# A change to a kernel

A Trainium2 kernel in raw Bass. Each change is traced through the code before it is run; then its result is given, and at the end why.

## The kernel

This version passes the check below. Parts that the changes do not touch are left out, as marked.

~~~python
from contextlib import ExitStack
import concourse.bass as bass
from concourse import mybir
F32 = mybir.dt.float32
F32R = mybir.dt.float32r
BF16 = mybir.dt.bfloat16
I8 = mybir.dt.int8
U8 = mybir.dt.uint8
I32 = mybir.dt.int32
ALU = mybir.AluOpType
ACT = mybir.ActivationFunctionType
AX = mybir.AxisListType
P = 128
# ... lines 14 to 19 left out
NORM_OPS = 13
# ... lines 21 to 23 left out
def positive(value):
    return value > 0 if isinstance(value, int) else True
def build_program(nc, x, ctx_t, ctx_n, row_mask, wq, wk, wv, wo, bo, gate, ffn_up, ffn_b1, ffn_down, ffn_b2,
                  w_int8, w_scale, q_bias, out):
    S, B, D = x.shape
    KT = D // P
    C = ctx_n.shape[1]
    CP = C + C % 2
    JT = 3
    CJ = C // JT
    INNER = wq.shape[2]
    DH = 64
    H = INNER // DH
    HH = H // 2
    PAIRS = HH // 2
    HID = ffn_up.shape[3]
    MT = HID // P
    SCALE = DH ** -0.5
    XSCALE = D ** -0.5
    assert JT * CJ == C and CJ <= P and S <= P and INNER == 2 * 512 and H * S <= 4 * 512
    GB = 4
    NG = B // GB
# ... lines 46 to 52 stand in the diff
        def sem(name):
            return ctx.enter_context(nc.semaphore(name))
# ... lines 55 to 57 left out
        x_all = sb("x_all", [S, B, D])
        ident = sb("ident", [P, P])
        ident_b = sb("ident_b", [P, P], BF16)
        bo_row = sb("bo_row", [S, D])
        xn_t = sb("xn_t", [P, KT, B, S])
        class Norm:
            def __init__(self, name, n):
# ... lines 65 to 67 left out
                self.half = sb(f"{name}_half", [S, n])
# ... lines 69 to 71 left out
                self.step = sem(f"{name}_step")
        norm1, norm2, norm3, norm4 = Norm("norm1", B), Norm("norm2", 1), Norm("norm3", GB), Norm("norm4", B)
        b1_col = sb("b1_col", [P, 3, MT])
        b2_part = sb("b2_part", [P, 3, KT])
        b2_col = sb("b2_col", [P, KT])
        gate_in = sb("gate_in", [P, KT, 2])
        gate_diff = sb("gate_diff", [P, KT])
        gate_rep = sb("gate_rep", [P, KT, P])
        mask_words = sb("mask_words", [S, B // 4], I32)
        mask_u8 = mask_words[:, :].bitcast(U8)
# ... lines 82 to 85 left out
        xn = [sb(f"xn{i}", [S, D])[:, :] for i in range(2)]
        extreme = sb("extreme", [S, 2, B])
        wi_words = sb("wi_words", [P, KT, D // 4], I32)
        wi_raw = wi_words[:, :, :].rearrange("p k n -> p (k n)").bitcast(I8)
        ws_row = sb("ws_row", [S, 2, D])
        qb_row = sb("qb_row", [S, 2, D])
        stage = [sb(f"stage{i}", [P, 2048]) for i in range(2)]
        up_hi, up_lo, down_hi, down_lo = {}, {}, {}, {}
# ... lines 94 to 99 left out
        with ExitStack() as attn:
            wq_sb = sb("wq_sb", [P, KT, INNER], F32, attn)
            wk_hi, wk_lo = (sb(f"wk_{n}", [P, KT, INNER], F32R, attn) for n in ("hi", "lo"))
            wv_hi, wv_lo = (sb(f"wv_{n}", [P, KT, INNER], F32R, attn) for n in ("hi", "lo"))
            ctx_raw = sb("ctx_raw", [P, KT, CP], F32, attn)
            ctx_hi, ctx_lo = (sb(f"ctx_{n}", [P, KT, CP], F32R, attn) for n in ("hi", "lo"))
# ... lines 106 to 108 left out
            wo_sb = sb("wo_sb", [P, H // 2, D], F32, attn)
# ... lines 110 to 115 left out
        ring_more = [sb(f"ring_more{i}", [P, JT * D + KT * CP]) for i in range(2)]
        ring = [stage[0][:, :], stage[1][:, :], ring_more[0][:, :], ring_more[1][:, :]]
        ring_n = [r[0:CJ, 0:JT * D].rearrange("p (j d) -> p j d", j=JT) for r in ring]
        ring_t = [r[:, JT * D:JT * D + KT * CP].rearrange("p (k c) -> p k c", k=KT) for r in ring]
        with ExitStack() as ffn:
            xs_hi, xs_lo = ([sb(f"xs_{n}{e}", [P, KT, GT], F32R, ffn) for e in range(3)] for n in ("hi", "lo"))
            not_one = sb("not_one", [P, GT], F32, ffn)
            hid = [sb(f"hid{i}", [P, GT], F32, ffn) for i in range(2)]
            hid_hi, hid_lo = ([sb(f"hid_{n}{i}", [P, GT], F32R, ffn) for i in range(3)] for n in ("hi", "lo"))
            y_t = sb("y_t", [P, KT, GT], F32, ffn)
            xn_more = sb("xn_more", [P, 2 * D], F32, ffn)
            xn += [xn_more[0:S, i * D:(i + 1) * D] for i in range(2)]
            ffn_weights(EXPERT0, ffn)
            ffn_weights(EXPERT1, ffn)
        spare = [r[:, JT * D + KT * CP:] for r in stage]
# ... lines 131 to 135 left out
        x_biased = sb("x_biased", [S, B, D])
        ratio = [sb(f"ratio{i}", [S, GB * D]) for i in range(2)]
        xi = [sb(f"xi{i}", [S, GB, D], BF16) for i in range(2)]
        xi_t = [sb(f"xi_t{i}", [P, 2 * GB, S], BF16) for i in range(2)]
        wi = sb("wi", [P, KT, D], BF16)
# ... lines 141 to 144 left out
        ratio_scale = sb("ratio_scale", [S, B])
        ratio_shift = sb("ratio_shift", [S, B])
# ... lines 147 to 152 stand in the diff
        weights_hi = sem("weights_hi")
        weights_split = sem("weights_split")
        ctx_loaded = sem("ctx_loaded")
        ctx_rounded = sem("ctx_rounded")
# ... lines 157 to 161 left out
        xn_t_ready = [sem(f"xn_t_ready{i}") for i in range(3)]
# ... lines 163 to 221 left out
        Q_UNIT, K_UNIT, V_UNIT = 0, 1, 5
        WO_STEP = 4
# ... lines 224 to 230 stand in the diff
        def attention_banks(j, tail):
            return (bank[2 + j % 2], bank[4 + j % 2], bank[6 + j % 2]) if tail else (bank[5], bank[6], bank[7])
# ... lines 233 to 236 left out
        def split_unit(first, project, u, c, s):
            if s == 0:
                return None if first and c == 0 else (u, HH - 1, c)
# ... lines 240 to 266 stand in the diff
                    here, there = slice(DH * e, DH * e + DH), slice(DH - DH * e, 2 * DH - DH * e)
                    eng.dma_start(q_parts[c][there, e].bitcast(F32), q_parts[c][here, e].bitcast(F32)) \
                       .then_inc(q_doubled, 16)
            def batch(b):
                double_q(2 * b + 1, 1)
                double_q(2 * b + 2, 0)
# ... lines 273 to 295 stand in the diff
            with eng.Fori(1, B // 4) as q:
# ... lines 297 to 301 left out
            for i in range(NG):
                for j in range(2):
                    eng.wait_ge(result_ready, 2 * i + j + 1)
                    b = GB * i + 2 * j
                    eng.dma_start(out[:, b:b + 2, :], result[i][:, 2 * D * j:2 * D * j + 2 * D]
# ... lines 307 to 309 left out
        def _(eng):
            eng.memset(ctx_raw[:, :, C:CP], 0.0).then_inc(consts, 1)
# ... lines 312 to 314 left out
            eng.affine_select(out=ident[:, :], in_=ident[:, :], compare_op=ALU.not_equal, fill=1.0, base=0,
                              pattern=[[-1, P]], channel_multiplier=1).then_inc(consts, 1)
            eng.affine_select(out=ident_b[:, :], in_=ident_b[:, :], compare_op=ALU.not_equal, fill=1.0, base=0,
                              pattern=[[-1, P]], channel_multiplier=1).then_inc(consts, 1)
            def add_bo(b):
                eng.wait_ge(xn_ready[0], b + 1)
                eng.tensor_tensor(x_all[:, b, :], x_all[:, b, :], bo_row[:, :], ALU.add).then_inc(bo_added, 1)
            def batch(b, last=False):
                for c, u, project, _ in halves(b, last):
                    for s in range(HH):
                        g, r = HH * u + s, s % 4
                        if s == 4 and c == 1 and not last:
                            add_bo(b + 1)
# ... lines 328 to 334 stand in the diff
                batch(b)
            batch(B - 1, last=True)
            def add_bias(i):
                for j in range(2):
                    b = GB * i + 2 * j
                    eng.tensor_tensor(x_biased[:, b:b + 2, :], x_all[:, b:b + 2, :], qb_row[:, :, :], ALU.add) \
# ... lines 341 to 349 left out
            for i in range(NG):
                for j in range(2):
                    eng.wait_ge(scaled_ready, 2 * i + j + 1)
                    eng.wait_ge(bias_added, 2 * i + j + 1)
                    half = result[i][:, 2 * D * j:2 * D * j + 2 * D]
                    eng.tensor_tensor(half, half, x_biased[:, GB * i + 2 * j:GB * i + 2 * j + 2, :]
# ... lines 356 to 379 stand in the diff
                   .then_inc(xn_t_ready[which], 1)
            def unit(f, k, cf):
                eng.wait_ge(proj_ready[k % 2], unit_count(f, k))
                if k == Q_UNIT:
                    ps = bank[0][:, 0:PAIRS * S].rearrange("p (a s) -> p a s", a=PAIRS)
                    for e in range(2):
                        rows = slice(DH * e, DH * e + DH)
                        q = eng.activation(q_parts[cf][rows, e, 0], ps[rows], ACT.Copy, scale=SCALE)
                    q.then_inc(hi_ready, 1)
                elif k < V_UNIT:
                    for e in range(2):
                        rows = slice(DH * e, DH * e + DH)
                        o = eng.activation(k_stack[cf][rows, 2 * (k - K_UNIT) + e, :], bank[k % 2][rows, 0:CP],
                                           ACT.Copy)
                    o.then_inc(hi_ready, 1)
                else:
                    eng.activation(v_sb[cf][:, k - V_UNIT, :], bank[k % 2][0:CJ, :], ACT.Copy) \
                       .then_inc(proj_used[k % 2], 1)
            def heads_out(u, c):
                eng.wait_ge(heads_ready, HH * (u + 1))
                eng.activation(heads_t[:, :, :],
                               heads_bank[c][:, 0:PAIRS * S].rearrange("p (a s) -> p a s", a=PAIRS), ACT.Copy) \
                   .then_inc(heads_t_ready, 1)
            def probs_out(g):
                eng.wait_ge(turned_ready, g + 1)
                eng.activation(probs_t[1][:, :, :], bank[5][0:CJ, 0:JT * S].rearrange("p (j s) -> p j s", j=JT),
                               ACT.Copy).then_inc(probs_t_ready[1], 1)
            def batch(b, first=False, last=False):
                for c, u, project, _ in halves(b, last):
                    for s in range(HH):
# ... lines 410 to 412 left out
                        if leaving:
                            unit(*leaving)
# ... lines 415 to 421 left out
                        eng.activation(probs[r][:, :], bank[2 + s % 2][0:S, 0:C], ACT.Exp,
                                       bias=neg_max[:, r:r + 1], accum_out=row_sum[:, r:r + 1]) \
# ... lines 424 to 434 stand in the diff
                batch(b)
# ... lines 436 to 438 left out
            def group_out(g):
                for i in range(2):
                    eng.wait_ge(xn_turned[2], 2 * g + i + 1)
                    for j in range(2):
                        o = eng.activation(xn_t[:, :, GB * g + 2 * i + j, :],
                                           bank[6 + i][:, j * KT * S:(j + 1) * KT * S]
                                           .rearrange("p (k s) -> p k s", k=KT), ACT.Copy)
                    o.then_inc(xn_t_ready[2], 1)
            def query(t, j):
                eng.activation(xq_t[j % 2], xn_t[:, :, t, :], ACT.Copy, scale=XSCALE).then_inc(query_ready, 1)
# ... lines 449 to 459 left out
            def attn_out(t, j, tail=False):
                eng.wait_ge(p2_turned, t + 1)
                eng.activation(attn_t[j % 2], attention_banks(j, tail)[1][0:CJ, 0:JT * S]
                               .rearrange("p (j s) -> p j s", j=JT), ACT.Copy).then_inc(p2_t_ready, 1)
            def relus(g, first=False):
                t0 = GB * (g - 1)
                for n in range(STAGES):
                    e, m = divmod(n, MT)
                    if not first:
# ... lines 469 to 474 left out
                        if n == ATTEND_STAGES[0] - 1:
                            eng.wait_ge(xn_t_ready[2], 2 * g)
                    eng.wait_ge(up_ready, STAGES * g + n + 1)
                    if positive(STAGES * g + n - 1):
# ... lines 479 to 484 stand in the diff
                        for j in attending(n, 1):
# ... lines 486 to 501 left out
            eng.wait_ge(xn_t_ready[2], 2 * NG)
# ... lines 503 to 512 left out
            def ratios(i):
                if i >= 2:
                    eng.wait_ge(clip_ready, i - 1)
                for j in range(GB):
                    b = GB * i + j
                    o = eng.activation(ratio[i % 2][:, j * D:(j + 1) * D], x_all[:, b, :], ACT.Identity,
                                       scale=ratio_scale[:, b:b + 1], bias=ratio_shift[:, b:b + 1])
                o.then_inc(ratio_ready, 1)
            def xi_out(i):
# ... lines 522 to 524 left out
                eng.activation(xi_t[i % 2][:, :, :], bank_b[i % 2][:, 0:2 * GB * S]
                               .rearrange("p (a s) -> p a s", a=2 * GB), ACT.Copy).then_inc(xi_t_ready, 1)
# ... lines 527 to 529 left out
                if i >= 1:
                    xi_out(i - 1)
# ... lines 532 to 551 stand in the diff
            def norm_stats(norm, j, b):
                eng.bn_stats(norm.stats[:, j, :], x_all[:, b, :]).then_inc(norm.step, 1)
            def norm_moments(norm, j):
                eng.bn_aggr(norm.moments[:, j, :], norm.stats[:, j, :]).then_inc(norm.step, 1)
            def norm_op(norm, base, i, cols):
                var, half, term, bits, rstd = (t[:, cols] for t in (norm.var, norm.half, norm.term, norm.bits,
                                                                    norm.rstd))
                if i != 1:
                    eng.wait_ge(norm.step, base + i)
                if i == 0:
                    o = eng.tensor_scalar(var, norm.moments[:, cols, 1], LN_EPS, None, ALU.add)
                elif i == 1:
                    o = eng.tensor_scalar(half, norm.moments[:, cols, 1], LN_EPS, -0.5, ALU.add, ALU.mult)
                elif i == 2:
                    o = eng.tensor_scalar(bits, var.bitcast(I32), 1, None, ALU.arith_shift_right)
                elif i == 3:
                    o = eng.tensor_scalar(bits, bits, -1.0, RSQRT_MAGIC, ALU.mult, ALU.add)
                elif i % 3 == 1:
                    o = eng.tensor_tensor(term, rstd, rstd, ALU.mult)
                elif i % 3 == 2:
                    o = eng.tensor_tensor(term, term, half, ALU.mult)
                else:
                    o = eng.scalar_tensor_tensor(out=rstd, in0=term, scalar=1.5, in1=rstd, op0=ALU.add, op1=ALU.mult)
                o.then_inc(norm.step, 1)
            def norm_batches(norm, base, first, n):
                for b in range(first, first + n):
                    norm_stats(norm, b, b)
                eng.wait_ge(norm.step, base + n)
                for b in range(first, first + n):
                    norm_moments(norm, b)
                for i in range(NORM_OPS):
                    norm_op(norm, base + 2 * n, i, slice(first, first + n))
                eng.wait_ge(norm.step, base + 2 * n + NORM_OPS)
            def normalise(which, norm, b, j, dest):
                return eng.tensor_scalar(dest, x_all[:, b, :], norm.moments[:, j, 0:1],
# ... lines 587 to 596 stand in the diff
                    ps = bank[0][:, 0:PAIRS * S].rearrange("p (a s) -> p a s", a=PAIRS)
                    for e in range(2):
                        rows = slice(DH * e, DH * e + DH)
                        q = eng.scalar_tensor_tensor(out=q_parts[cf][rows, e, 1], in0=ps[rows], scalar=SCALE,
                                                     in1=q_parts[cf][rows, e, 0].bitcast(F32),
                                                     op0=ALU.mult, op1=ALU.subtract)
                    q.then_inc(proj_used[0], 1)
                else:
                    for e in range(2):
                        here, there = slice(DH * e, DH * e + DH), slice(DH - DH * e, 2 * DH - DH * e)
                        h = 2 * (k - K_UNIT) + e
                        o = eng.tensor_tensor(k_stack[cf][there, h, :], bank[k % 2][here, 0:CP],
                                              k_stack[cf][here, h, :].bitcast(F32), ALU.subtract)
                    o.then_inc(proj_used[k % 2], 1)
# ... lines 611 to 617 left out
            def x_update(b, u, c):
                eng.wait_ge(wo_ready, u + 1)
                eng.tensor_tensor(x_all[:, b, :], x_all[:, b, :], heads_bank[c][0:S, 0:D], ALU.add) \
                   .then_inc(x_added, 1)
            def split_shared(g):
                src = xn_t[:, :, bass.ds(GB * g, GB), :].rearrange("p k b s -> p k (b s)")
                eng.tensor_copy(xs_hi[SHARED][:, :, :], src).then_inc(xs_step, 1)
                eng.wait_ge(xs_step, 3 * g + 1)
                eng.tensor_tensor(xs_lo[SHARED][:, :, :], src, xs_hi[SHARED][:, :, :].bitcast(F32), ALU.subtract) \
                   .then_inc(xs_ready, 1)
            def choose_experts(g):
                eng.wait_ge(gate_ready, g + 1)
                eng.tensor_scalar(not_one[:, :], (bank[1] if isinstance(g, int) and g == 0 else bank[5])[:, 0:GT], 0.0, None, ALU.is_le).then_inc(not_one_ready, 1)
            def batch(b, first=False, last=False):
                for c, u, project, bf in halves(b, last):
                    for s in range(HH):
# ... lines 634 to 643 left out
                        if leaving and leaving[1] < V_UNIT:
                            unit_lo(*leaving)
# ... lines 646 to 648 left out
                        if s == WO_STEP + 1 and not (first and c == 0):
                            eng.wait_ge(bo_added, b if c == 0 else b + 1)
# ... lines 651 to 658 stand in the diff
                            split_shared(0)
                        if last and c == 1 and s == 4:
# ... lines 661 to 663 left out
            def norm2_waits(b, c, s):
                if (c, s) == (0, WO_STEP + 2):
                    eng.wait_ge(x_added, 2 * b + 2)
                if (c, s) == (0, WO_STEP + 3):
                    eng.wait_ge(norm2.step, (2 + NORM_OPS) * b + 1)
            def norm2_steps(b, c, s):
                base = (2 + NORM_OPS) * b
                if (c, s) == (0, WO_STEP + 2):
                    norm_stats(norm2, 0, b)
                if (c, s) == (0, WO_STEP + 3):
                    norm_moments(norm2, 0)
                if c == 1 and s <= 4:
                    for i in range(3 * s, min(3 * s + 3, NORM_OPS)):
                        norm_op(norm2, base + 2, i, slice(0, 1))
# ... lines 678 to 693 stand in the diff
            eng.tensor_tensor(b2_col[:, :], b2_col[:, :], b2_part[:, 2, :], ALU.add).then_inc(gate_step, 1)
            eng.tensor_copy(gate_rep[:, :, :], gate_diff[:, :].rearrange("p (k a) -> p k a", a=1)
                            .broadcast_to([P, KT, P])).then_inc(gate_step, 1)
            eng.tensor_scalar(mask_bias[:, :], mask_u8, 1.0, NEG_BIG, ALU.subtract, ALU.mult).then_inc(mask_ready, 1)
# ... lines 698 to 701 left out
            def finish_attention(n):
                base = (2 + NORM_OPS) * (B - 1)
                if n == SUM_STAGE:
                    x_update(B - 1, 2 * B - 1, 1)
                    eng.wait_ge(x_added, 2 * B)
                    norm_stats(norm2, 0, B - 1)
                    eng.wait_ge(norm2.step, base + 1)
                    norm_moments(norm2, 0)
                if NORM2_STAGE <= n < NORM2_STAGE + 3:
                    i = 5 * (n - NORM2_STAGE)
                    for i in range(i, min(i + 5, NORM_OPS)):
                        norm_op(norm2, base + 2, i, slice(0, 1))
                if n == NORM2_STAGE + 3:
                    eng.wait_ge(norm2.step, base + 2 + NORM_OPS)
# ... lines 716 to 724 left out
            def mask_expert1(g):
                eng.wait_ge(xs_ready, 3 * g + 2)
                for part in (xs_hi, xs_lo):
                    o = eng.tensor_tensor(part[EXPERT1][:, :, :], part[SHARED][:, :, :].bitcast(F32),
                                          part[EXPERT0][:, :, :].bitcast(F32), ALU.subtract)
# ... lines 730 to 737 left out
            def update(t, j, tail=False):
                eng.wait_ge(mix_ready, t + 1)
                eng.wait_ge(rcp2_ready, t + 1)
                eng.scalar_tensor_tensor(out=x_all[:, t, :], in0=attention_banks(j, tail)[2][0:S, 0:D],
                                         scalar=row_rcp[:, j:j + 1], in1=x_all[:, t, :],
                                         op0=ALU.mult, op1=ALU.add).then_inc(x2_added, 1)
            def last_stats(t):
                norm_stats(norm4, t, t)
                for e, op in enumerate((ALU.max, ALU.min)):
                    eng.tensor_reduce(extreme[:, e, bass.ds(t, 1)], x_all[:, t, :], AX.X, op).then_inc(extreme_step, 1)
            def hidden(g, first=False, last=False):
                t0 = GB * (g - 1)
                for n in range(STAGES):
# ... lines 751 to 761 left out
                    eng.tensor_tensor(hid_lo[n % 3][:, :], hid[n % 2][:, :], hid_hi[n % 3][:, :].bitcast(F32),
                                      ALU.subtract).then_inc(hid_ready, 1)
                    if first:
# ... lines 765 to 774 stand in the diff
                        norm3_steps(g - 1, n)
                        for j in attending(n, 4):
                            eng.wait_ge(x2_added, t0 + j + 1)
                            last_stats(t0 + j)
# ... lines 779 to 789 stand in the diff
                if n == STATS_STAGE:
                    eng.wait_ge(y_added, 2 * g + 2)
                if n == MOMENTS_STAGE:
                    eng.wait_ge(norm3.step, (2 * GB + NORM_OPS) * g + GB)
            def norm3_steps(g, n):
                base = (2 * GB + NORM_OPS) * g
                if n == STATS_STAGE:
                    for j in range(GB):
                        norm_stats(norm3, j, GB * g + j)
                if n == MOMENTS_STAGE:
                    for j in range(GB):
                        norm_moments(norm3, j)
                if RSTD_STAGE <= n < NORMAL_STAGE:
                    for i in range(5 * (n - RSTD_STAGE), min(5 * (n - RSTD_STAGE) + 5, NORM_OPS)):
                        norm_op(norm3, base + 2 * GB, i, slice(0, GB))
                if n == NORMAL_STAGE:
                    eng.wait_ge(norm3.step, base + 2 * GB + NORM_OPS)
# ... lines 807 to 823 left out
            eng.wait_ge(norm4.step, t0)
# ... lines 825 to 839 left out
            eng.wait_ge(norm4.step, t0 + B)
            for b in range(t0, B):
                norm_moments(norm4, b)
            eng.wait_ge(norm4.step, 2 * B)
# ... lines 844 to 849 left out
            eng.wait_ge(norm4.step, 2 * B + NORM_OPS)
# ... lines 851 to 868 left out
            def quantise(i):
# ... lines 870 to 875 left out
                eng.tensor_scalar(xi[i % 2][:, :, :].rearrange("s g d -> s (g d)"), ratio[i % 2][:, :],
                                  ROUND_MAGIC, ROUND_MAGIC, ALU.add, ALU.subtract).then_inc(clip_ready, 1)
# ... lines 878 to 891 left out
        def _(eng):
# ... lines 893 to 897 left out
            def unit(f, k, cf, bf):
                if positive(unit_count(f, k) - 1):
                    eng.wait_ge(proj_used[k % 2], unit_count(f, k) - 1)
                if k == Q_UNIT:
                    if cf == 0:
                        eng.wait_ge(xn_t_ready[0], bf + 1)
                    for p in range(PAIRS):
                        for kt in range(KT):
                            col = (PAIRS * cf + p) * P
                            m = eng.matmul(bank[0][:, p * S:(p + 1) * S], wq_sb[:, kt, col:col + P],
                                           xn_t[:, kt, bf, :], start=(kt == 0), stop=(kt == KT - 1))
                else:
                    if k == K_UNIT and cf == 0:
                        eng.wait_ge(ctx_split, bf + 1)
                    n = 0
                    for kt in range(KT):
                        if k < V_UNIT:
                            col = (PAIRS * cf + k - K_UNIT) * P
                            w = [t[:, kt, col:col + P] for t in (wk_hi, wk_lo)]
                            a = [t[:, kt, :] for t in (ctx_hi, ctx_lo)]
                            dest = bank[k % 2][:, 0:CP]
                        else:
                            row = (k - V_UNIT) * CJ
                            w = [t[:, kt, row:row + CJ] for t in (ctx_hi, ctx_lo)]
                            a = [t[:, kt, 512 * cf:512 * cf + 512] for t in (wv_hi, wv_lo)]
                            dest = bank[k % 2][0:CJ, :]
                        for wp, ap in split_products((w, a)):
                            m = eng.matmul(dest, wp, ap, start=(n == 0), stop=(n == 3 * KT - 1))
                            n += 1
                m.then_inc(proj_ready[k % 2], 1)
            def scores(g, u, c, s):
                if s == 0:
                    eng.wait_ge(q_doubled, 32 * (u + 1))
                if s % 2 == 0:
                    eng.wait_ge(proj_used[(K_UNIT + s // 2) % 2], unit_count(u, K_UNIT + s // 2))
# ... lines 933 to 944 left out
            def mix_values(g, u, c, s, tokens_turned=None):
                if s == 0:
                    for k in range(V_UNIT, 8):
# ... lines 948 to 950 left out
                    if c == 0 and positive(u - 2):
                        eng.wait_ge(xn_t_ready[1], tokens_turned)
                    if c == 1:
                        eng.wait_ge(xn_t_ready[0], tokens_turned)
                eng.wait_ge(probs_t_ready[s % 2], HH // 2 * u + s // 2 + 1)
                rows = slice(DH * (s % 2), DH * (s % 2) + DH)
# ... lines 957 to 959 left out
                                   start=(j == 0), stop=(j == JT - 1))
# ... lines 961 to 966 stand in the diff
                m.then_inc(wo_ready, 1)
            def gate_difference(g):
                for k in range(KT):
                    m = eng.matmul((bank[1] if isinstance(g, int) and g == 0 else bank[5])[:, 0:GT], gate_rep[:, k, :],
# ... lines 971 to 973 left out
            def batch(b, first=False, last=False):
                for c, u, project, bf in halves(b, last):
                    for s in range(HH):
                        g, n = HH * u + s, HH * c + s
                        scores(g, u, c, s)
                        if last and c == 1 and s == 2:
                            eng.wait_ge(gate_step, 4)
# ... lines 981 to 986 stand in the diff
                        if s == NORM_STEP and positive(u):
# ... lines 988 to 994 left out
                        if not (first and n < 3):
                            back = s < 3
                            turned = (B if last else b + 2) if c == 1 else b - 1
                            mix_values(g - 3, u - 1 if back else u, (1 - c) if back else c, (s - 3) % HH, turned)
            eng.wait_ge(consts, 3)
            turn_tokens(0, 0, heads_bank[0])
            eng.wait_ge(wq_loaded, 16)
            unit(0, 0, 0, 0)
            eng.wait_ge(weights_split, 1)
            for k in range(K_UNIT, V_UNIT):
                unit(0, k, 0, 0)
# ... lines 1006 to 1012 stand in the diff
            batch(B - 1, last=True)
# ... lines 1014 to 1019 left out
            def turn_y(g):
                if positive(g):
                    eng.wait_ge(x2_added, GB * g)
                for i in range(2):
                    eng.wait_ge(y_ready, KT * g + KT)
                    for j in range(2):
                        for k in range(KT):
                            t = eng.transpose(bank[6 + i][0:S, j * D + k * P:j * D + (k + 1) * P],
                                              y_t[:, k, (2 * i + j) * S:(2 * i + j + 1) * S], ident[:, :])
                    t.then_inc(y_turned, 1)
            def down(g, n):
                e, m = divmod(n, MT)
                eng.wait_ge(hid_ready, STAGES * g + n + 1)
# ... lines 1033 to 1039 stand in the diff
                        mm = eng.matmul(bank[3 + k][:, 0:GT], wp, ap, start=(n == 0 and i == 0),
                                        stop=(n == STAGES - 1 and i == 2))
# ... lines 1042 to 1071 left out
            def mix_context(g, j, tail=False):
# ... lines 1073 to 1078 left out
                for i in range(JT):
                    m = eng.matmul(attention_banks(j, tail)[2][0:S, 0:D], attn_t[j % 2][:, i, :],
                                   ring_n[j][:, i, :], start=(i == 0), stop=(i == JT - 1))
                m.then_inc(mix_ready, 1)
            def feed_forward(g, first=False, last=False):
                for n in range(STAGES):
                    e, m = divmod(n, MT)
# ... lines 1086 to 1092 stand in the diff
                    for k in range(KT):
                        w = [t[e][:, k, m * P:(m + 1) * P] for t in (up_hi, up_lo)]
# ... lines 1095 to 1098 left out
                    if first and n == PROJECT_STAGE:
                        project_out(2 * B - 1, 1)
# ... lines 1101 to 1108 stand in the diff
                        gate_difference(g + 1)
                    if n == TURN_GROUP_STAGE and not first:
                        turn_group(g - 1)
                    if not first:
# ... lines 1113 to 1117 left out
                            turn_attn(g - 1, j)
                        for j in attending(n, 3):
# ... lines 1120 to 1125 stand in the diff
            with eng.Fori(1, NG - 1) as g:
                feed_forward(g)
# ... lines 1128 to 1146 left out
            def products(i):
# ... lines 1148 to 1150 left out
                for h in range(2):
                    if i >= 2:
                        eng.wait_ge(scaled_ready, 2 * (i - 2) + h + 1)
                    for j in range(2):
                        for k in range(KT):
                            m = eng.matmul(bank[2 * (i % 2) + h][0:S, j * D:(j + 1) * D],
# ... lines 1157 to 1164 left out
def kernel(**inputs):
# ... lines 1166 to 1199 left out
    for name, a in laid.items():
        a = np.ascontiguousarray(a)
        arrays[f"in_{name}"] = a
        args.append(nc.dram_tensor(f"in_{name}", a.shape, mb.dt.from_np(a.dtype), kind="ExternalInput").ap())
    s, b, d = laid["x"].shape
    args.append(nc.dram_tensor("out_0", (s, b, d), mb.dt.float32, kind="ExternalOutput").ap())
# ... lines 1206 to 1208 left out
~~~

## The check

Each version is built for the chip and then run in the instruction-level simulator with its race detector on. The run must end, and the outputs must be finite and agree with the reference within bounds. A version can fail by a data race, a semaphore race, a deadlock, NaN or inf, wrong values, a read of memory that it has not written, or a refusal by the build. The simulator fills memory that was never written with NaN and refuses most reads of bytes that still belong to an earlier tile. The race detector takes semaphore waits and drains, with what follows from them, as order. Queue order serves between TensorE's matmuls and transposes, except in the row-tile case below; on another engine it does not order a compute instruction's write after an earlier compute instruction's read, whatever the distance. It also counts as data races, when nothing orders them, two engines on one PSUM bank and 32-partition quadrant, reads included; two matmuls from different row tiles of one tiling mode into one bank and quadrant; and two Pool instructions in which different Q7 cores both read or both write the same 16 partitions, the cores being counted from each operand's start partition. A wait on an engine's compute instruction covers its earlier compute instructions. Most reads of SBUF or PSUM bytes last written under another tensor's name are refused, padding included.

## Change 1, to the kernel above

~~~diff
--- before.py
+++ after.py
@@ -46,7 +46,7 @@
     GT = GB * S
     STAGES = 3 * MT
     SHARED, EXPERT0, EXPERT1 = 0, 1, 2
-    NW = 2 + 6
+    SMALL_LOADS = 9
     with ExitStack() as ctx:
         def sb(name, shape, dt=F32, stack=ctx):
             return stack.enter_context(nc.sbuf_tensor(name, shape, dt))
@@ -147,6 +147,7 @@
         result = [r[0:S, 0:GB * D] for r in ring]
         x_loaded = [sem(f"x_loaded{i}") for i in range(2)]
         small_loaded = sem("small_loaded")
+        bo_loaded = sem("bo_loaded")
         wq_loaded = sem("wq_loaded")
         wo_loaded = sem("wo_loaded")
         stage_loaded = [sem(f"stage_loaded{i}") for i in range(2)]
@@ -224,7 +225,7 @@
         NORM_STEP = 6
         TURN_Y_STAGE, UPDATE_STAGE, STATS_STAGE, MOMENTS_STAGE, RSTD_STAGE, NORMAL_STAGE = 1, 2, 3, 4, 5, 8
         GATE_STAGE, TURN_GROUP_STAGE = 7, 9
-        PROJECT_STAGE, SUM_STAGE, NORM2_STAGE, TOKENS_STAGE = 0, 1, 2, 6
+        PROJECT_STAGE, SUM_STAGE, NORM2_STAGE, TOKENS_STAGE = 0, 1, 2, 10
         ATTEND_STAGES = (11, 14, 17, 19)
         def attending(n, step):
             return [j for j, start in enumerate(ATTEND_STAGES) if start + step == n]
@@ -240,27 +241,45 @@
             return (u + 1, s - 1, 1 - c) if project else None
         def halves(b, last):
             return [(0, 2 * b, True, b), (1, 2 * b + 1, not last, b + 1)]
-        MATRICES = ([(wk[:, :, :], wk_hi, wk_lo), (wv[:, :, :], wv_hi, wv_lo)]
-                    + [m for e in range(3) for m in ((ffn_up[e], up_hi[e], up_lo[e]),
-                                                     (ffn_down[e], down_hi[e], down_lo[e]))])
-        EARLY = 4
+        PIECES = []
+        for c in range(2):
+            for src, hi, lo in ((wk, wk_hi, wk_lo), (wv, wv_hi, wv_lo)):
+                half = slice(512 * c, 512 * c + 512)
+                PIECES.append((src[:, :, half], hi[:, :, half], lo[:, :, half],
+                               stage[len(PIECES) % 2][:, 1024 * c:1024 * c + 1024]
+                               .rearrange("p (a b) -> p a b", a=KT)))
+        FFN_PIECE = len(PIECES)
+        for e in range(3):
+            for src, hi, lo in ((ffn_up[e], up_hi[e], up_lo[e]), (ffn_down[e], down_hi[e], down_lo[e])):
+                PIECES.append((src, hi[:, :, :], lo[:, :, :], stage[len(PIECES) % 2][:, :]
+                               .rearrange("p (a b) -> p a b", a=src.shape[1])))
+        EXPERT_PIECE = FFN_PIECE + 2
+        SPLIT_STAGES = (0, 4, 8, 12)
         @block.sync
         def _(eng):
+            def load_piece(i):
+                src, _, _, place = PIECES[i]
+                if i >= FFN_PIECE:
+                    eng.wait_ge(weights_split, i - 1)
+                eng.dma_start(place, src).then_inc(stage_loaded[i % 2], 16)
+            def load_wq(c):
+                half = slice(512 * c, 512 * c + 512)
+                eng.dma_start(wq_sb[:, :, half], wq[:, :, half]).then_inc(wq_loaded, 16)
             eng.dma_start(x_all[:, 0:GB, :], x[:, 0:GB, :]).then_inc(x_loaded[0], 16)
-            def load_matrix(i):
-                if i >= 2:
-                    eng.wait_ge(weights_split, i - 1)
-                eng.dma_start(stage[i % 2][:, :], MATRICES[i][0].rearrange("p a b -> p (a b)")) \
-                   .then_inc(stage_loaded[i % 2], 16)
-            load_matrix(0)
-            eng.dma_start(wq_sb[:, :, :], wq).then_inc(wq_loaded, 16)
             eng.wait_ge(consts, 1)
             eng.dma_start(ctx_raw[:, :, 0:C], ctx_t[0]).then_inc(ctx_loaded, 16)
-            load_matrix(1)
+            load_piece(0)
+            load_wq(0)
+            load_piece(1)
+            load_piece(2)
+            load_wq(1)
+            eng.dma_start(bo_row[:, :], bo.rearrange("(a n) -> a n", a=1).broadcast_to([S, D])) \
+               .then_inc(bo_loaded, 16)
+            load_piece(3)
             eng.dma_start(x_all[:, GB:B, :], x[:, GB:B, :]).then_inc(x_loaded[1], 16)
-            eng.dma_start(wo_sb[:, :, :], wo).then_inc(wo_loaded, 16)
             eng.wait_ge(ctx_split, 1)
             eng.dma_start(ctx_raw[:, :, 0:C], ctx_t[1]).then_inc(ctx_loaded, 16)
+            eng.dma_start(wo_sb[:, :, :], wo).then_inc(wo_loaded, 16)
             def double_q(f, c):
                 eng.wait_ge(proj_used[0], unit_count(f, Q_UNIT))
                 for e in range(2):
@@ -273,23 +292,33 @@
                 eng.wait_ge(ctx_split, b + 2)
                 eng.dma_start(ctx_raw[:, :, 0:C], ctx_t[b + 2]).then_inc(ctx_loaded, 16)
             double_q(0, 0)
-            load_matrix(2)
-            load_matrix(3)
+            load_piece(FFN_PIECE)
+            load_piece(FFN_PIECE + 1)
             batch(0)
-            for i in range(4, 6):
-                load_matrix(i)
+            eng.dma_start(b1_col[:, :, :], ffn_b1).then_inc(small_loaded, 16)
+            eng.dma_start(b2_part[:, :, :], ffn_b2).then_inc(small_loaded, 16)
+            eng.dma_start(gate_in[:, :, :], gate).then_inc(small_loaded, 16)
+            eng.dma_start(mask_words[:, :], row_mask).then_inc(small_loaded, 16)
+            eng.dma_start(wi_words[:, :, :], w_int8).then_inc(small_loaded, 16)
+            for j in range(2):
+                eng.dma_start(ws_row[:, j, :], w_scale.rearrange("(a n) -> a n", a=1).broadcast_to([S, D])) \
+                   .then_inc(small_loaded, 16)
+                eng.dma_start(qb_row[:, j, :], q_bias.rearrange("(a n) -> a n", a=1).broadcast_to([S, D])) \
+                   .then_inc(small_loaded, 16)
+            for i in range(EXPERT_PIECE, EXPERT_PIECE + 2):
+                load_piece(i)
             with eng.Fori(1, B - 2) as b:
                 batch(b)
             double_q(2 * B - 3, 1)
             double_q(2 * B - 2, 0)
             double_q(2 * B - 1, 1)
-            for i in range(6, NW):
-                load_matrix(i)
+            for i in range(EXPERT_PIECE + 2, len(PIECES)):
+                load_piece(i)
             def load_ring_n(b, r):
                 eng.dma_start(ring_n[r], ctx_n[b].rearrange("(j p) d -> p j d", j=JT)).then_inc(ring_n_loaded[r], 16)
             def load_ring_t(b, r):
                 eng.dma_start(ring_t[r][:, :, 0:C], ctx_t[b]).then_inc(ring_t_loaded[r], 16)
-            eng.wait_ge(weights_split, NW)
+            eng.wait_ge(weights_split, len(PIECES))
             for r in range(4):
                 load_ring_t(r, r)
                 load_ring_n(r, r)
@@ -328,7 +357,7 @@
                         eng.wait_ge(rcp_ready, g + 1)
                         eng.tensor_tensor(probs[r][:, :], probs[r][:, :], row_rcp[:, r:r + 1].broadcast_to([S, C]),
                                           ALU.mult).then_inc(probs_ready, 1)
-            eng.wait_ge(small_loaded, 16 * 10)
+            eng.wait_ge(bo_loaded, 16)
             add_bo(0)
             batch(0)
             with eng.Fori(1, B - 1) as b:
@@ -356,24 +385,10 @@
                                       .rearrange("s a d -> s (a d)"), ALU.add).then_inc(result_ready, 1)
         @block.scalar
         def _(eng):
-            eng.dma_start(bo_row[:, :], bo.rearrange("(a n) -> a n", a=1).broadcast_to([S, D])) \
-               .then_inc(small_loaded, 16)
-            eng.dma_start(b1_col[:, :, :], ffn_b1).then_inc(small_loaded, 16)
-            eng.dma_start(b2_part[:, :, :], ffn_b2).then_inc(small_loaded, 16)
-            eng.dma_start(gate_in[:, :, :], gate).then_inc(small_loaded, 16)
-            eng.dma_start(mask_words[:, :], row_mask).then_inc(small_loaded, 16)
-            eng.dma_start(wi_words[:, :, :], w_int8).then_inc(small_loaded, 16)
-            for j in range(2):
-                eng.dma_start(ws_row[:, j, :], w_scale.rearrange("(a n) -> a n", a=1).broadcast_to([S, D])) \
-                   .then_inc(small_loaded, 16)
-            eng.dma_start(qb_row[:, 0, :], q_bias.rearrange("(a n) -> a n", a=1).broadcast_to([S, D])) \
-               .then_inc(small_loaded, 16)
-            eng.dma_start(qb_row[:, 1, :], q_bias.rearrange("(a n) -> a n", a=1).broadcast_to([S, D])) \
-               .then_inc(small_loaded, 16)
-            def split_matrix_hi(i):
+            def piece_hi(i):
+                _, hi, _, place = PIECES[i]
                 eng.wait_ge(stage_loaded[i % 2], 16 * (i // 2 + 1))
-                eng.activation(MATRICES[i][1][:, :, :].rearrange("p a b -> p (a b)"), stage[i % 2][:, :], ACT.Copy) \
-                   .then_inc(weights_hi, 1)
+                eng.activation(hi, place, ACT.Copy).then_inc(weights_hi, 1)
             def tokens_out(which, b, psum):
                 eng.wait_ge(xn_turned[which], b + 1)
                 eng.activation(xn_t[:, :, b, :], psum[:, 0:KT * S].rearrange("p (k s) -> p k s", k=KT), ACT.Copy) \
@@ -424,11 +439,19 @@
                            .then_inc(exp_ready, 1)
                         if s % 2 == 1 and not (first and c == 0 and s < 2):
                             probs_out(g - 2)
-            split_matrix_hi(0)
+                        if first and s == WO_STEP:
+                            piece_hi(FFN_PIECE + c)
+            eng.wait_ge(ctx_loaded, 16)
+            eng.activation(ctx_hi[:, :, :], ctx_raw[:, :, :], ACT.Copy).then_inc(ctx_rounded, 1)
+            piece_hi(0)
             tokens_out(0, 0, heads_bank[0])
-            unit(0, 0, 0)
-            split_matrix_hi(1)
-            for k in range(1, 8):
+            piece_hi(1)
+            for k in range(4):
+                unit(0, k, 0)
+            piece_hi(2)
+            unit(0, 4, 0)
+            piece_hi(3)
+            for k in range(V_UNIT, 8):
                 unit(0, k, 0)
             batch(0, first=True)
             with eng.Fori(1, B - 1) as b:
@@ -479,6 +502,8 @@
                         eng.wait_ge(hid_ready, STAGES * g + n - 1)
                     eng.activation(hid[n % 2][:, :], bank[n % 3][:, 0:GT], ACT.Relu, bias=b1_col[:, e, m:m + 1]) \
                        .then_inc(relu_ready, 1)
+                    if first and n in SPLIT_STAGES:
+                        piece_hi(EXPERT_PIECE + SPLIT_STAGES.index(n))
                     if first and n == TOKENS_STAGE:
                         tokens_out(1, B - 1, heads_bank[0])
                     if not first:
@@ -532,20 +557,14 @@
             xi_out(NG - 1)
         @block.vector
         def _(eng):
-            def split_matrix_lo(i):
-                _, hi, lo = MATRICES[i]
+            def piece_lo(i):
+                _, hi, lo, place = PIECES[i]
                 eng.wait_ge(weights_hi, i + 1)
-                eng.tensor_tensor(lo[:, :, :].rearrange("p a b -> p (a b)"), stage[i % 2][:, :],
-                                  hi[:, :, :].rearrange("p a b -> p (a b)").bitcast(F32), ALU.subtract) \
-                   .then_inc(weights_split, 1)
-            def split_matrix(i):
-                eng.wait_ge(stage_loaded[i % 2], 16 * (i // 2 + 1))
-                eng.tensor_copy(MATRICES[i][1][:, :, :].rearrange("p a b -> p (a b)"), stage[i % 2][:, :]) \
-                   .then_inc(weights_hi, 1)
-                split_matrix_lo(i)
+                eng.tensor_tensor(lo, place, hi.bitcast(F32), ALU.subtract).then_inc(weights_split, 1)
             def split_ctx(b):
-                eng.wait_ge(ctx_loaded, 16 * (b + 1))
-                eng.tensor_copy(ctx_hi[:, :, :], ctx_raw[:, :, :]).then_inc(ctx_rounded, 1)
+                if not (isinstance(b, int) and b == 0):
+                    eng.wait_ge(ctx_loaded, 16 * (b + 1))
+                    eng.tensor_copy(ctx_hi[:, :, :], ctx_raw[:, :, :]).then_inc(ctx_rounded, 1)
                 eng.wait_ge(ctx_rounded, b + 1)
                 eng.tensor_tensor(ctx_lo[:, :, :], ctx_raw[:, :, :], ctx_hi[:, :, :].bitcast(F32), ALU.subtract) \
                    .then_inc(ctx_split, 1)
@@ -587,10 +606,10 @@
                                          norm.rstd[:, bass.ds(j, 1)], ALU.subtract, ALU.mult) \
                           .then_inc(xn_ready[which], 1)
             eng.wait_ge(x_loaded[0], 16)
-            norm_batches(norm1, 0, 0, GB)
+            norm_batches(norm1, 0, 0, 1)
             normalise(0, norm1, 0, 0, xn[0])
             split_ctx(0)
-            split_matrix_lo(0)
+            piece_lo(0)
             def unit_lo(f, k, cf):
                 eng.wait_ge(hi_ready, hi_count(f, k))
                 if k == Q_UNIT:
@@ -651,8 +670,12 @@
                             x_update(b - 1 if c == 0 else b, u - 1, 1 - c)
                         if s == WO_STEP and c == 0 and not last:
                             normalise(0, norm1, b + 1, b + 1, xn[0])
-                        if first and s == WO_STEP:
-                            split_matrix(2 + c)
+                        if first:
+                            norm1_steps(n)
+                            if n == 3:
+                                piece_lo(3)
+                        if first and s == WO_STEP + 1:
+                            piece_lo(FFN_PIECE + c)
                         if not first:
                             norm2_steps(b - 1, c, s)
                         if last and c == 1 and s == 2:
@@ -678,16 +701,33 @@
                 if c == 1 and s == 5:
                     eng.wait_ge(norm2.step, base + 2 + NORM_OPS)
                     normalise(1, norm2, b, 0, xn[1])
+            def norm1_steps(n):
+                base, rest = 2 * GB + 2 * NORM_OPS, B - GB
+                if n == 1:
+                    eng.wait_ge(x_loaded[1], 16)
+                if 1 <= n <= 6:
+                    for b in range(GB + (n - 1) * rest // 6, GB + n * rest // 6):
+                        norm_stats(norm1, b, b)
+                if n == 7:
+                    eng.wait_ge(norm1.step, base + rest)
+                    for b in range(GB, B):
+                        norm_moments(norm1, b)
+                if 8 <= n <= 12:
+                    for i in range(3 * (n - 8), min(3 * (n - 8) + 3, NORM_OPS)):
+                        norm_op(norm1, base + 2 * rest, i, slice(GB, B))
+                if n == 13:
+                    eng.wait_ge(norm1.step, base + 2 * rest + NORM_OPS)
             unit_lo(0, 0, 0)
-            split_matrix_lo(1)
-            for k in range(1, V_UNIT):
+            unit_lo(0, 1, 0)
+            piece_lo(1)
+            for k in range(2, V_UNIT):
                 unit_lo(0, k, 0)
-            eng.wait_ge(x_loaded[1], 16)
-            norm_batches(norm1, 2 * GB + NORM_OPS, GB, B - GB)
+            piece_lo(2)
+            norm_batches(norm1, 2 + NORM_OPS, 1, GB - 1)
             batch(0, first=True)
             with eng.Fori(1, B - 1) as b:
                 batch(b)
-            eng.wait_ge(small_loaded, 16 * 10)
+            eng.wait_ge(small_loaded, 16 * SMALL_LOADS)
             eng.tensor_tensor(gate_diff[:, :], gate_in[:, :, 1], gate_in[:, :, 0], ALU.subtract).then_inc(gate_step, 1)
             eng.tensor_tensor(b2_col[:, :], b2_part[:, 0, :], b2_part[:, 1, :], ALU.add).then_inc(gate_step, 1)
             eng.wait_ge(gate_step, 2)
@@ -765,10 +805,10 @@
                         finish_attention(n)
                     if first and n == 3:
                         mask_expert0(0)
-                    if first and n == 6:
+                    if first and n == 7:
                         mask_expert1(0)
-                    if first and n in (1, 5, 9, 13):
-                        split_matrix(EARLY + (n - 1) // 4)
+                    if first and n - 1 in SPLIT_STAGES:
+                        piece_lo(EXPERT_PIECE + SPLIT_STAGES.index(n - 1))
                     if not first:
                         if n == UPDATE_STAGE:
                             y_update(g - 1)
@@ -779,11 +819,11 @@
                     if n == GATE_STAGE + 1 and not last:
                         choose_experts(g + 1)
                     if n == MT + 2 and not last:
-                        if first:
-                            eng.wait_ge(xn_t_ready[1], B)
                         split_shared(g + 1)
                     if n == 2 * MT + 2 and not last:
                         mask_expert0(g + 1)
+                if first:
+                    eng.wait_ge(xn_t_ready[1], B)
                 if not last:
                     mask_expert1(g + 1)
             def norm3_waits(g, n):
@@ -961,6 +1001,8 @@
                 m.then_inc(heads_ready, 1)
             def project_out(u, c):
                 eng.wait_ge(heads_t_ready, u + 1)
+                if isinstance(u, int) and u == 0:
+                    eng.wait_ge(wo_loaded, 16)
                 for p in range(PAIRS):
                     m = eng.matmul(heads_bank[c][0:S, 0:D], heads_t[:, p, :], wo_sb[:, PAIRS * c + p, :],
                                    start=(p == 0), stop=(p == PAIRS - 1))
@@ -981,6 +1023,12 @@
                             eng.wait_ge(proj_used[1], unit_count(u, 7))
                             gate_difference(0)
                         if project:
+                            if first and c == 0 and s == 0:
+                                eng.wait_ge(wq_loaded, 32)
+                            if first and c == 0 and s == K_UNIT:
+                                eng.wait_ge(weights_split, 3)
+                            if first and c == 0 and s == V_UNIT:
+                                eng.wait_ge(weights_split, 4)
                             unit(u + 1, s, 1 - c, bf)
                         if s == WO_STEP and not (first and c == 0):
                             project_out(u - 1, 1 - c)
@@ -1006,7 +1054,6 @@
             eng.wait_ge(weights_split, 2)
             for k in range(V_UNIT, 8):
                 unit(0, k, 0, 0)
-            eng.wait_ge(wo_loaded, 16)
             batch(0, first=True)
             with eng.Fori(1, B - 1) as b:
                 batch(b)
@@ -1033,7 +1080,7 @@
                 if n == 0 and positive(g):
                     eng.wait_ge(y_ready, KT * g)
                 if isinstance(g, int) and g == 0 and m == 0 and e > 0:
-                    eng.wait_ge(weights_split, 4 + 2 * e)
+                    eng.wait_ge(weights_split, FFN_PIECE + 2 + 2 * e)
                 for k in range(KT):
                     w = [t[e][:, m, k * P:(k + 1) * P] for t in (down_hi, down_lo)]
                     for i, (wp, ap) in enumerate(split_products((w, (hid_hi[n % 3][:, :], hid_lo[n % 3][:, :])))):
@@ -1086,7 +1133,7 @@
                     if m == 0:
                         eng.wait_ge(xs_ready, 3 * g + e + 1)
                         if isinstance(g, int) and g == 0:
-                            eng.wait_ge(weights_split, 3 + 2 * e)
+                            eng.wait_ge(weights_split, FFN_PIECE + 1 + 2 * e)
                     if positive(STAGES * g + n - 2):
                         eng.wait_ge(relu_ready, STAGES * g + n - 2)
                     i = 0
@@ -1101,8 +1148,6 @@
                         eng.wait_ge(not_one_ready, 1)
                     if first and n == TOKENS_STAGE:
                         turn_tokens(1, B - 1, heads_bank[0])
-                    if first and n == GATE_STAGE:
-                        eng.wait_ge(xn_t_ready[1], B)
                     if n == TURN_Y_STAGE and not first:
                         turn_y(g - 1)
                     if n == GATE_STAGE and not last:
@@ -1120,6 +1165,8 @@
                             mix_context(g - 1, j)
                     if n >= 2:
                         down(g, n - 2)
+                if first:
+                    eng.wait_ge(xn_t_ready[1], B)
                 down(g, STAGES - 2)
                 down(g, STAGES - 1)
             feed_forward(0, first=True)
~~~

### Trace

1. Diff order.
   - `NW` goes; `SMALL_LOADS = 9`, new semaphore `bo_loaded`.
   - `TOKENS_STAGE` 6 to 10.
   - `PIECES` replaces `MATRICES`: ten entries, the first four being halves of wk/wv in halves of `stage[0]` and `stage[1]`; `SPLIT_STAGES`.
   - Sync: piece loads on `stage_loaded`, wq in two halves on `wq_loaded`, wo later, bo and small loads moved here.
   - Pool: waits `bo_loaded`.
   - Scalar: `piece_hi`, first rounding of `ctx_hi`, expert pieces in `relus`.
   - Vector: `piece_lo`, norm1 for one batch, then three, the rest in `norm1_steps`; `mask_expert1(0)` at 7; `xn_t_ready[1]` wait later.
   - Tensor: `wo_loaded` wait moved; `wq_loaded` and `weights_split` waits added, other `weights_split` counts changed; `xn_t_ready[1]` wait moved.

2. Shapes. `stage` is [P, 2048]; a half viewed with a=KT is KT by 512, so KT = 2, D = 256, HID = 1024, MT = 8, STAGES = 24. Piece list: 0 wk half 0 in stage[0][0:1024], 1 wv half 0 in stage[1][0:1024], 2 wk half 1 in stage[0][1024:2048], 3 wv half 1 in stage[1][1024:2048], 4 and 5 shared up/down, 6 to 9 experts. The halves do not overlap. F32R is written by ScalarE and VectorE from SBUF, with matching dims.

3. Reuse of the stages. `if i >= FFN_PIECE: eng.wait_ge(weights_split, i - 1)`: piece 4 waits 3 (pieces 0 to 2 split), piece 5 waits 4, piece 6 waits 5, piece 9 waits 8. Every overwritten stage has been read by then. Piece 2 needs no such wait for its bytes, as it writes a fresh half.

4. What does `stage_loaded` count now? Sync issues `load_piece(0)`, `load_wq(0)`, `load_piece(1)`, `load_piece(2)` with no wait between them. Pieces 0 and 2 both do `.then_inc(stage_loaded[0], 16)`. Scalar's `piece_hi(0)` waits `stage_loaded[0] >= 16`, then reads stage[0][0:1024]. Is piece 2's DMA held until that wait has passed? Its only possible guard, the `i >= FFN_PIECE` branch, is skipped at i = 2. Both DMAs can be in flight together, so the 16 can be made of increments from piece 2, or a mix. The Trainium skill's DMA page says completion is not FIFO per issuing engine and that two DMAs in flight on one semaphore can pass the earlier one's wait before its data landed. In the version before, load 2 waited for `weights_split >= 1`, which put it after the wait for 16.

5. The same question for pieces 1 and 3 on `stage_loaded[1]`. Between them stand piece 2, `load_wq(1)` and the bo load, but no wait. `piece_hi(1)` waits 16, so either DMA can meet it. Waits for 32 in `piece_hi(2)` and `piece_hi(3)` are full totals at that time: piece 4 starts only after split 3, which follows `piece_hi(2)`.

6. `wq_loaded`: `load_wq(0)` and `load_wq(1)` each add 16 with no wait between, while tensor's first `eng.wait_ge(wq_loaded, 16)` precedes `unit(0, 0, 0, 0)`, which reads columns 0:512. A third instance. The later wait for 32 covers both halves for `unit(1, ...)`.

7. Other DMA semaphores. `small_loaded`: 5 + 4 = 9 increments and a single wait for 16 * 9, the total. `bo_loaded`: one DMA. `ctx_loaded`: load 1 waits `ctx_split >= 1`, which follows scalar's wait for 16. `x_loaded` keeps a semaphore for each of its two concurrent loads. None of these has the ambiguity.

8. norm1 counts. First batch: 1 + 1 + 13 = 15 = `2 + NORM_OPS`. Next three: 3 + 3 + 13 = 19, total 34. `norm1_steps` base is 8 + 26 = 34. Stats run n = 1..6, moments at 7 after base + rest, ops 0..12 at n = 8..12 from base + 2*rest, end wait at 13. Batch 0 normalises token 1 from the early group, and batch 1 starts after n = 13. The counts agree.

9. ctx rounding. Scalar waits `ctx_loaded >= 16`; sync issued that load after `consts >= 1`, so the pad columns were zeroed. Vector waits `ctx_rounded >= 1` before subtracting; its own second increment comes later. Ordered.

10. Start-up cycle? Scalar does `piece_hi(0)`, tokens, `piece_hi(1)`, units 0 to 3, `piece_hi(2)`, unit 4, `piece_hi(3)`. Vector's `piece_lo(1)` follows `unit_lo` 1 and `piece_lo(3)` stands at n = 3; tensor needs 4 at s = 5. Sync's piece 5 needs 4 and precedes `batch(0)`'s `double_q(1, 1)`, needed only at c = 1. No cycle appears.

11. Expert writes. Waits at tensor: up e = 1 waits 7 (vector n = 1), down e = 1 waits 8 (n = 5), e = 2 waits 9 and 10 (n = 9, 13), all before use at n = 8 or 16 and later. Could `piece_hi(6)` at n = 0 overwrite bytes of `wo_sb` that `project_out(2*B-1, 1)` still reads? `up_ready >= 1` precedes that projection in tensor's queue, so it does not order it. Addresses depend on S, C and omitted allocations; `wo_sb` stands late in the attention stack and the first expert tensor early, so overlap is not established.

12. Token B-1: scalar `tokens_out` at n = 10 precedes relu 11, and vector and tensor wait `xn_t_ready[1] >= B` at the end of the first pass. Group 1 at stage 7 needs tokens 4 to 7, which earlier scalar work covers for B well above 8. B is not printed.

13. Weighing: the mixed counts on `stage_loaded[0]`, `stage_loaded[1]` and `wq_loaded` are structural, whatever the timing, and met at the very start. The data read after such a wait is also unordered with its DMA, but the defect lies in which increment meets the wait. The forecast is a semaphore race, first at `stage_loaded[0]` or `wq_loaded`.

Verdict before the run: it fails with a semaphore race (chance of passing: 14 in 100).

### Result

The version failed with a semaphore race.

~~~text
SemaphoreRace: Activation (I-437) waits for semaphore $110 stage_loaded0 >= 16, which can be met by SP (I-55) (incremented it to 16) and also by SP (I-58) (incremented it to 32): on hardware the wait may pass after either.
~~~

## Trying a fix

Step 4 found it: Activation I-437 is the wait in `piece_hi(0)`, SP I-55 and I-58 are pieces 0 and 2, both counted on $110 `stage_loaded0`. Steps 5 and 6 name the twins. In the patch each of the unguarded loads of steps 4 to 6 gets a count that no other load in flight adds to; waiting between loads would serialise them.

~~~diff
--- before.py
+++ after.py
@@ -149,7 +149,7 @@
         small_loaded = sem("small_loaded")
         bo_loaded = sem("bo_loaded")
-        wq_loaded = sem("wq_loaded")
+        wq_loaded = [sem(f"wq_loaded{i}") for i in range(2)]
         wo_loaded = sem("wo_loaded")
-        stage_loaded = [sem(f"stage_loaded{i}") for i in range(2)]
+        stage_loaded = [sem(f"stage_loaded{i}") for i in range(4)]
         weights_hi = sem("weights_hi")
         weights_split = sem("weights_split")
@@ -262,8 +262,8 @@
                 if i >= FFN_PIECE:
                     eng.wait_ge(weights_split, i - 1)
-                eng.dma_start(place, src).then_inc(stage_loaded[i % 2], 16)
+                eng.dma_start(place, src).then_inc(stage_loaded[i % 4], 16)
             def load_wq(c):
                 half = slice(512 * c, 512 * c + 512)
-                eng.dma_start(wq_sb[:, :, half], wq[:, :, half]).then_inc(wq_loaded, 16)
+                eng.dma_start(wq_sb[:, :, half], wq[:, :, half]).then_inc(wq_loaded[c], 16)
             eng.dma_start(x_all[:, 0:GB, :], x[:, 0:GB, :]).then_inc(x_loaded[0], 16)
             eng.wait_ge(consts, 1)
@@ -388,5 +388,5 @@
             def piece_hi(i):
                 _, hi, _, place = PIECES[i]
-                eng.wait_ge(stage_loaded[i % 2], 16 * (i // 2 + 1))
+                eng.wait_ge(stage_loaded[i % 4], 16 * (i // 4 + 1))
                 eng.activation(hi, place, ACT.Copy).then_inc(weights_hi, 1)
             def tokens_out(which, b, psum):
@@ -1025,5 +1025,5 @@
                         if project:
                             if first and c == 0 and s == 0:
-                                eng.wait_ge(wq_loaded, 32)
+                                eng.wait_ge(wq_loaded[1], 16)
                             if first and c == 0 and s == K_UNIT:
                                 eng.wait_ge(weights_split, 3)
@@ -1047,5 +1047,5 @@
             eng.wait_ge(consts, 3)
             turn_tokens(0, 0, heads_bank[0])
-            eng.wait_ge(wq_loaded, 16)
+            eng.wait_ge(wq_loaded[0], 16)
             unit(0, 0, 0, 0)
             eng.wait_ge(weights_split, 1)
~~~

Pieces 0 to 3 no longer share a count. Piece i + 4 reuses the semaphore of piece i only after `weights_split` reaches i + 3, hence after the wait for piece i. Targets become 16, 32 and 48. Each wq half has its own 16. Three more semaphores are needed, likely within the limit. The remaining risk is a fault hidden behind the first, such as the early `piece_hi(EXPERT_PIECE)` write over attention memory; a pass is more likely. Chance of passing: 80 in 100.

The patched version passed the check.

The message names the shared count on `stage_loaded[0]` and the pass bears it out; the other two shared counts went in the same patch, so the run does not test them one by one. The pass also shows that three more semaphores fit and, in the simulator, that the early `piece_hi(EXPERT_PIECE)` write the forecast feared brings no failure. The patched version was not run on a chip. The patch is a cure: it adds no wait and gives up no overlap. The printed loads show no further place to mend.

## Why change 1 failed

The rule comes from the message and the Trainium skill's DMA page: while two DMAs on one semaphore are in flight, a count short of their total does not prove that the earlier one's data landed. Only the total proves it, for both. Before the change, `if i >= 2: eng.wait_ge(weights_split, i - 1)` put load 2 behind split 0, and `wq` came in one DMA. On a chip `piece_hi(0)` could round bytes of `stage[0]` that have not landed.

The trace in hindsight. The forecast was right, and step 4 decided it. Steps 5 and 6 named two more instances, `stage_loaded[1]` and `wq_loaded`, which the message does not report; the patched version has neither. Step 5's reason for the waits for 32 covers only `stage_loaded[0]`; for `stage_loaded[1]` it is that piece 5 waits for `weights_split` to reach 4, which follows `piece_hi(3)`. The patched version changes only semaphores and the waits on them, and leaves the order of work in steps 8 to 12 as it was, so its run settles for the simulator the start-up cycle of step 10 and the `wo_sb` doubt of step 11. Step 11's remark on where the tensors stand rested on left-out allocations and sizes, and its word "early" is not borne out by the printed order, in which `ffn_weights(EXPERT0, ffn)` comes after `ring_more`, `xs_hi`, `hid`, `y_t` and `xn_more`; step 12's size of B was assumed.

To carry over. When a change splits a load into pieces or drops a wait between DMAs, check for each semaphore that some wait reads before the full total whether a second DMA can add to it too early. It is safe if the second DMA is ordered after that wait, or after the increments that the wait counts; disjoint destinations do not help.
